# A change to a kernel

A Trainium2 kernel in raw Bass. Each change is traced through the code before it is run; then its result is given, and at the end why.

## The inputs

From the reference program:

~~~python
kernel_name = 'mk_cond_resid_d1_seqx_r4_586c96'
~~~

The reference program's inputs, by name, type and shape:

~~~text
x: float32 [128, 64, 1024]
cond_512: float32 [128, 128]
L0_cond_weights: float32 [4, 64, 64, 3]
L0_cond_biases: float32 [4, 64]
L0_cond_mod_w: float32 [4, 64, 128]
L0_cond_mod_b: float32 [4, 64]
~~~

## The kernel

This version passes the check below. Parts that the changes do not touch are left out, as marked.

~~~python
from contextlib import ExitStack
import concourse.bass as bass
from concourse import mybir
ALU = mybir.AluOpType
ACT = mybir.ActivationFunctionType
F32 = mybir.dt.float32
F32R = mybir.dt.float32r
B = 128
C = 64
NG = 4
NGR = B // NG
NC = NG * C
# ... lines 13 to 27 stand in the diff
ORDER = PROLOGUE + [x for b in range(B) for x in units_of(b)]
PLACE = {x: n for n, x in enumerate(ORDER)}
def build(nc, xin, xe, cw, a2, b1, q3, ed, wt, mwt, bb, st, eye, out):
    with ExitStack() as ctx:
        def sb(name, shape, dt=F32):
            return ctx.enter_context(nc.sbuf_tensor(name, shape, dt))
        def sem(name):
            return ctx.enter_context(nc.semaphore(name))
# ... lines 36 to 45 stand in the diff
        Q2f = sb("Q2f", [128, 3, NC])
        Q2h = sb("Q2h", [128, 3, NC], F32R)
        Q2l = sb("Q2l", [128, 2, NC], F32R)
        Q3f = sb("Q3f", [128, 2, NC])
        Q3h = sb("Q3h", [128, 2, NC], F32R)
        Q3l = sb("Q3l", [128, NC], F32R)
        ID = sb("ID", [128, NC])
        A2h = sb("A2h", [128, 512], F32R)
        A2l = sb("A2l", [128, 512], F32R)
        B1h = sb("B1h", [128, 6, 2, C], F32R)
        B1l = sb("B1l", [128, 6, 2, C], F32R)
        B1dh = sb("B1dh", [128, 3, 2, C], F32R)
        B1dl = sb("B1dl", [128, 3, 2, C], F32R)
        Ch = sb("Ch", [128, 4, 128], F32R)
# ... lines 60 to 67 stand in the diff
        AA = sb("AA", [128, 4, B])
        DD = sb("DD", [128, 4, B])
        RR = sb("RR", [128, 4, B])
        tmp = sb("tmp", [128, 4, B])
        kt = sb("kt", [128, B])
        D10 = sb("D10", [128, B])
        D10c = sb("D10c", [128, B])
        D21 = sb("D21", [128, B])
        D32 = sb("D32", [128, B])
        inv3 = sb("inv3", [128, B])
        b0z = sb("b0z", [128, B])
        cv = sb("cv", [128, B])
# ... lines 80 to 131 stand in the diff
            return eng.matmul(o, wl_, rh, start=False, stop=last)
        def lone_mm(eng, o, wh_, wl_, r, first, last):
            eng.matmul(o, wh_, r, start=first, stop=False)
            return eng.matmul(o, wl_, r, start=False, stop=last)
# ... lines 136 to 147 stand in the diff
            edge_at[(0, k)] = (0, k)
        for c in range(1, B // EC):
            for k in range(4):
                edge_at[(EC // NG * c - 5 + k, 3)] = (c, k)
        lo, hi = slice(0, 64), slice(64, 128)
# ... lines 153 to 202 stand in the diff
                sp.wait_ge(s_st[i], 16 * len(range(i, NQ, TR)))
        @block.tensor
        def _(pe):
            def conv(b):
# ... lines 207 to 225 stand in the diff
                if n >= NP:
                    pe.wait_ge(s_ce, n - NP + 1)
                def a_(o, p, d, first, last):
                    w = [t[:, 256 * p + 128 * d:256 * p + 128 * d + 128] for t in (A2h, A2l)]
                    if p == 0:
# ... lines 231 to 243 left out
                if u == 0:
                    pe.wait_ge(s_q3h, g + 1)
                    pe.wait_ge(s_q3l, 2 * g + 2)
# ... lines 247 to 250 left out
                    m = a_(o[0], 1, 1, True, True)
                elif u == 2:
                    pe.wait_ge(s_q2h, 2 * g + 2)
                    pe.wait_ge(s_q2l, 2 * g + 2)
                    b_(o[0], 0, 0, True, False)
# ... lines 256 to 261 stand in the diff
                    b_(o[0], 2, 1, False, False)
                    b_(o[0], 2, 2, False, True)
                    m = b_(o[1], 3, 2, True, True)
                elif u == 4:
                    pe.wait_ge(s_gh, 2 * g + 1)
                    pe.wait_ge(s_gl, 3 * g + 1)
# ... lines 268 to 270 left out
                elif u == 5:
                    pe.wait_ge(s_gh, 2 * g + 2)
                    pe.wait_ge(s_gl, 3 * g + 3)
# ... lines 274 to 280 left out
            def edge(c, k):
                pe.wait_ge(s_ed, 5 * c + k + 1)
# ... lines 283 to 289 left out
                elif k == 2:
                    for t in range(3):
                        m = pe.matmul(pe_[:, 0:10 * EC], E[:, 2, t, :], U[:, :, t:t + 10], start=t == 0, stop=t == 2)
                else:
                    for t in range(3):
                        m = pe.matmul(pe_[:, 0:4 * EC], E[:, 3, t, :], XB[:, :, t:t + 7:2], start=t == 0, stop=t == 2)
                m.then_inc(s_e, 1)
# ... lines 297 to 303 stand in the diff
            pe.wait_ge(s_sc, SC_SQ)
            for l in (0, 1, 3):
                m = pe.matmul(ps[:, l * 128:l * 128 + 128], WSQ[:, l, :], tmp[0:64, l, :], start=True, stop=True)
            m.then_inc(s_pp, 1)
# ... lines 308 to 317 stand in the diff
            pe.matmul(pe_[:, 0:128], WSM1[:].rearrange("p r i -> p (r i)"), tmp[0:64, 0, :], start=True, stop=True
                      ).then_inc(s_pp, 1)
            for x in PROLOGUE[9:]:
                unit(*x)
            pe.wait_ge(s_sc, SC_K2)
            pe.matmul(pe_[:, 0:128], WSM[:, 0, :], tmp[0:64, 1, :], start=True, stop=True).then_inc(s_pp, 1)
            pe.wait_ge(s_sc, SC_K3)
            pe.matmul(pe_[:, 0:128], WSM[:, 1, :], tmp[0:64, 3, :], start=True, stop=True).then_inc(s_pp, 1)
            for b in range(B):
                for x in units_of(b):
                    unit(*x)
                conv(b)
                if divmod(b, NG) in edge_at:
# ... lines 331 to 353 stand in the diff
                    act.wait_ge(s_c, cnt(g - 1, 1))
                act.copy(Q3h[:], Q3f[:]).then_inc(s_q3h, 1)
            def high(g, u):
                act.wait_ge(s_ce, cnt(g, u))
                if u < 2:
                    v = slice(0, 2) if u == 0 else slice(2, 3)
                    if g:
                        act.wait_ge(s_c, cnt(g - 1, 3))
                    act.copy(Q2h[:, v], Q2f[:, v]).then_inc(s_q2h, 1)
                elif u < 4:
                    v = slice(0, 2) if u == 2 else slice(2, 4)
                    if g:
                        act.wait_ge(s_c, cnt(g - 1, 6))
                    act.copy(Gh[:, v], Gf[:, v]).then_inc(s_gh, 1)
                else:
# ... lines 369 to 460 stand in the diff
                    pool.wait_ge(s_q2h, 2 * g + 1)
                    pool.tensor_tensor(Q2l[:], Q2f[:, 0:2], r32(Q2h[:, 0:2]), ALU.subtract).then_inc(s_q2l, 1)
# ... lines 463 to 469 stand in the diff
                    pool.tensor_tensor(Gl[:, 0:2], Gf[:, 0:2], r32(Gh[:, 0:2]), ALU.subtract).then_inc(s_gl, 1)
                elif u == 3:
# ... lines 472 to 513 stand in the diff
                    q3_low(g + 3)
                if b % Q == 1 and b > Q:
                    finish(b // Q - 1)
            finish(NQ - 1)
        @block.vector
        def _(dve):
            chain = [0]
            def link(ins):
                chain[0] += 1
                ins.then_inc(s_ch, 1)
                dve.wait_ge(s_ch, chain[0])
            def reached(ins):
                ins.then_inc(s_sc, 1)
            tt = dve.tensor_tensor
            bias = lambda l: BB[:, 0, l:l + 1]
# ... lines 529 to 534 stand in the diff
                src = pg[n % NP]
                two, lone = v3(src[:, :], 2), v3(src[:, 0:NC], 1)
                if u < 2:
                    if g:
                        dve.wait_ge(s_q2h, 2 * g - 1 + u)
                        dve.wait_ge(s_q2l, 2 * g - 1 + u)
                    if u == 0:
                        m = tt(v4(Q2f[:, 0:2]), two, bc2(gs(D21, g), 2, C), ALU.mult)
                    else:
                        m = tt(v4(Q2f[:, 2:3]), lone, bc2(gs(D21, g), 1, C), ALU.mult)
                elif u < 4:
                    if g:
                        dve.wait_ge(s_gh, 2 * g - 3 + u)
                        dve.wait_ge(s_gl, 3 * g - 2 if u == 2 else 3 * g)
# ... lines 549 to 570 stand in the diff
                if k == 0:
                    v = Y1[:, :, 0:7]
                    link(tt(v, pe_[:, 0:7 * EC].rearrange("p (b n) -> p b n", n=7), bc(b0z[:, cs], 7), ALU.add))
                    tt(ZE[lo, :, 1:8], v[lo], bc(D10[lo, cs], 7), ALU.mult)
                    tt(ZE[hi, :, 0:7], v[hi], bc(D10[hi, cs], 7), ALU.mult).then_inc(s_ed, 1)
                elif k == 1:
# ... lines 577 to 591 left out
                    m.then_inc(s_ed, 1)
                elif k == 2:
                    v = Y1[:, :, 0:10]
                    link(tt(v, pe_[:, 0:10 * EC].rearrange("p (b n) -> p b n", n=10), bc(DD[:, 2, cs], 10), ALU.mult))
                    for h, o in ((lo, 2), (hi, 0)):
                        m = dve.tensor_scalar(HH[h, :, o:o + 10], v[h], BB[h, 0, 2:3], None, ALU.add)
                    link(m)
# ... lines 599 to 605 stand in the diff
                    link(tt(v, pe_[:, 0:4 * EC].rearrange("p (b n) -> p b n", n=4), bc(DD[:, 3, cs], 4), ALU.mult))
                    for h, n, x in ((lo, 0, 1), (hi, 2, 4)):
                        for r, d in ((0, lo), (1, hi)):
                            m = dve.scalar_tensor_tensor(
                                out=EP[d, cs, n:n + 2], in0=v[h, :, r:r + 3:2], scalar=BB[h, 0, 3:4],
                                in1=XE[h, cs, x + r:x + r + 3:2], op0=ALU.add, op1=ALU.add)
                    m.then_inc(s_ed, 1)
            def newton(l):
                link(tt(tmp[:, l], RR[:, l], RR[:, l], ALU.mult))
                link(tt(tmp[:, l], tmp[:, l], AA[:, l], ALU.mult))
# ... lines 616 to 623 stand in the diff
            dve.wait_ge(s_pp, 1)
            link(tt(S[:], psv, bc(BB[:, 1, :], B), ALU.add))
            reached(tt(tmp[:, 2], S[:, 2], S[:, 2], ALU.mult))
            tt(tmp[:, 0:2], S[:, 0:2], S[:, 0:2], ALU.mult)
# ... lines 628 to 678 stand in the diff
            tt(WSM1[:], WSM1[:], w1(2), ALU.add)
            link(tt(WSM, WT[:, 2:4, 0], WT[:, 2:4, 1], ALU.add))
            tt(WSM, WSM, WT[:, 2:4, 2], ALU.add)
            reached(dve.tensor_scalar(tmp[:, 0], DD[:, 1], bias(0), None, ALU.mult))
# ... lines 683 to 685 left out
            dve.wait_ge(s_pp, 4)
# ... lines 687 to 692 left out
            dve.wait_ge(s_pp, 5)
            link(tt(kt[:], pe_[:, 0:128], DD[:, 2, :], ALU.mult))
            link(dve.tensor_scalar(kt[:], kt[:], bias(2), None, ALU.add))
            reached(tt(tmp[:, 3], kt[:], S[:, 3, :], ALU.mult))
            dve.wait_ge(s_pp, 6)
# ... lines 698 to 726 stand in the diff
        for r in range(2):
            for h in range(2):
                t = 2 * d + h - r
                if 0 <= t < 3: cw[r, :, d, h, :] = w[0, :, :, t]
                if 2 * d + h < 3: cw[r, :, 2 + d, h, :] = w[0, :, :, 2 * d + h]
    a2 = np.zeros((2, C, 8, C), f)
    for s in range(4):
        a2[:, :, 4 + s, :] = w[2, :, :, min(s, 2)]
# ... lines 735 to 744 stand in the diff
            q3[r, :, p, :] = w[3, :, :, min(2 * p + r, 2)].T
    ed = np.zeros((2, C, 4, 3, 2, C), f)
    for s in range(2):
        ed[s, :, :, :, s, :] = w.transpose(2, 0, 3, 1)
        ed[s, :, 1, :, s, :] = w[1].transpose(0, 2, 1)
    wt = w.transpose(2, 0, 3, 1)
    wt = np.stack([wt, wt], axis=3)
# ... lines 752 to 758 stand in the diff
_ORDER = ["xin", "xe", "cw", "a2", "b1", "q3", "ed", "wt", "mwt", "bb", "st", "eye"]
def kernel(x, cond_512, L0_cond_weights, L0_cond_biases, L0_cond_mod_w, L0_cond_mod_b):
    import numpy as np
    import concourse.bacc as bacc
    from concourse.bass_utils import run_bass_kernel_spmd
    d = layouts(*(np.asarray(a) for a in (x, cond_512, L0_cond_weights, L0_cond_biases, L0_cond_mod_w,
                                          L0_cond_mod_b)))
    nc = bacc.Bacc("TRN2", target_bir_lowering=False, num_devices=1)
    arrays = {f"in_{n}": d[n] for n in _ORDER}
    args = [nc.dram_tensor(f"in_{n}", d[n].shape, F32, kind="ExternalInput").ap() for n in _ORDER]
# ... lines 769 to 773 stand in the diff
~~~

## The check

Each version is built for the chip and then run in the instruction-level simulator with its race detector on. The run must end, and the outputs must be finite and agree with the reference within bounds. A version can fail by a data race, a semaphore race, a deadlock, NaN or inf, wrong values, a read of memory that it has not written, or a refusal by the build. The simulator fills memory that was never written with NaN and refuses most reads of bytes that still belong to an earlier tile. The race detector takes semaphore waits and drains, with what follows from them, as order. Queue order serves between TensorE's matmuls and transposes, except in the row-tile case below; on another engine it does not order a compute instruction's write after an earlier compute instruction's read, whatever the distance. It also counts as data races, when nothing orders them, two engines on one PSUM bank and 32-partition quadrant, reads included; two matmuls from different row tiles of one tiling mode into one bank and quadrant; and two Pool instructions in which different Q7 cores both read or both write the same 16 partitions, the cores being counted from each operand's start partition. A wait on an engine's compute instruction covers its earlier compute instructions. Most reads of SBUF or PSUM bytes last written under another tensor's name are refused, padding included.

## Change 1, to the kernel above

~~~diff
--- before.py
+++ after.py
@@ -13,15 +13,17 @@
 Q = 2
 NQ = B // Q
 L2 = 512
-XW = L2 + 4
+HW = L2 // 2 + 2
+XW = 3 * HW
 EC = 32
-XR = 4
-XH = 3
+XR = 3
+XH = 2
 TR = 3
 NP = 3
+ND = 5
 EPS = 1e-8 * (C * 9)
 PROLOGUE = [(0, 0), (0, 1), (0, 2), (0, 3), (1, 0), (1, 1), (0, 4), (0, 5), (0, 6), (1, 2), (1, 3)]
-SLOTS = [[(1, 4), (2, 0), (2, 1)], [(1, 5), (1, 6)], [(2, 2)], [(2, 3)]]
+SLOTS = [[(1, 4), (1, 5), (1, 6)], [(2, 0), (2, 1)], [(2, 2)], [(2, 3)]]
 def units_of(b):
     g, i = divmod(b, NG)
     return [(g + d, u) for d, u in SLOTS[i] if g + d < NGR]
@@ -36,10 +38,11 @@
         X = sb("X", [128, XR, Q, XW])
         xh = sb("xh", [128, XH, Q, XW], F32R)
         xl = sb("xl", [128, XH, Q, XW], F32R)
+        M = sb("M", [128, 2, 256])
         T = sb("T", [128, TR, Q, L2])
-        Wf = sb("Wf", [128, 5, NC])
-        Wh = sb("Wh", [128, 2, 5 * NG, 2, C], F32R)
-        Wl = sb("Wl", [128, 2, 5 * NG, 2, C], F32R)
+        Wf = sb("Wf", [128, 8, NC])
+        W = sb("W", [128, 2, 7, 2, 2, NC], F32R)
+        Wx = sb("Wx", [128, 2, NC], F32R)
         Gf = sb("Gf", [128, 4, NC])
         Gh = sb("Gh", [128, 4, NC], F32R)
         Gl = sb("Gl", [128, 3, NC], F32R)
@@ -60,8 +63,6 @@
         Cl = sb("Cl", [128, 4, 128], F32R)
         q3s = sb("q3s", [128, 2, C])
         E = sb("E", [128, 4, 3, 128])
-        MW = sb("MW", [128, 4, 128])
-        ST = sb("ST", [128, B])
         BB = sb("BB", [128, 2, 4])
         EYE = sb("EYE", [128, C])
         S = sb("S", [128, 4, B])
@@ -80,52 +81,58 @@
         one = sb("one", [128, 1])
         XE = sb("XE", [128, B, 9])
         EP = sb("EP", [128, B, 4])
-        XS = sb("XS", [128, EC, 9])
         ZE = sb("ZE", [128, EC, 8])
         Y = sb("Y", [128, EC, 14])
         U = sb("U", [128, EC, 12])
         HH = sb("HH", [128, EC, 12])
-        XB = sb("XB", [128, EC, 9])
-        Y1 = sb("Y1", [128, EC, 13])
-        Y2 = sb("Y2", [128, EC, 12]); PAD = sb("PAD", [128, 4900])
         WSM1 = sb("WSM1", [64, 2, C])
+        WS = sb("WS", [64, 768])
         b1s = sb("b1s", [128, 14, C])
-        A2f = sb("A2f", [128, 512])
-        Cf = sb("Cf", [128, 4, 128])
         Tw = T[0:64].rearrange("p s q k -> p (s q k)")
         WT = Tw[:, 0:1536].rearrange("p (l t m) -> p l t m", l=4, t=3)
         SQ = Tw[:, 1536:3072].rearrange("p (l t m) -> p l t m", l=4, t=3)
-        WSQ = X[0:64, XR - 1, 0, 0:512].rearrange("p (l m) -> p l m", l=4)
-        WSM = X[0:64, XR - 1, 1, 0:256].rearrange("p (l m) -> p l m", l=2)
-        b1p = Wf[:].rearrange("p v n -> p (v n)")
-        b1w = b1s[:].rearrange("p s i -> p (s i)")
+        WSQ = WS[:, 0:512].rearrange("p (l m) -> p l m", l=4)
+        WSM = WS[:, 512:768].rearrange("p (l m) -> p l m", l=2)
+        flat = lambda t, a, e: t[:].rearrange("p a b -> p (a b)")[:, a:e]
+        MW = flat(Gf, 0, 512).rearrange("p (l m) -> p l m", l=4)
+        ST = flat(Gf, 512, 512 + B)
+        b1p = flat(Wf, 0, 14 * C)
+        A2f = flat(Wf, 1024, 1536)
+        Cf = flat(Wf, 1536, 2048).rearrange("p (d m) -> p d m", d=4)
+        b1w = flat(b1s, 0, 14 * C)
+        XS = flat(b1s, 0, 9 * EC).rearrange("p (b n) -> p b n", n=9)
+        XB = flat(b1s, 9 * EC, 18 * EC).rearrange("p (b n) -> p b n", n=9)
+        Y1 = flat(AA, 0, 13 * EC).rearrange("p (b n) -> p b n", n=13)
+        Y2 = flat(RR, 0, 12 * EC).rearrange("p (b n) -> p b n", n=12)
         def psum(name):
             return ctx.enter_context(nc.psum_tensor(name, [128, 512], F32))
         po = [psum("po0"), psum("po1")]
         pg = [psum(f"pg{i}") for i in range(NP)]
         pe_ = psum("pe")
-        ps = psum("ps")
+        pb = [psum("pm0"), psum("pm1")]
+        pm = [p[:, 0:256] for p in pb]
+        ps = pb[1]
         s_in = {n: sem("i_" + n) for n in ("mwt", "st", "bb", "wt", "q3", "a2", "cw", "b1", "ed", "xe", "eye")}
         s_x = [sem(f"x{i}") for i in range(XR)]
         s_st = [sem(f"st{i}") for i in range(TR)]
         s_w = [sem("w0"), sem("w1")]
-        s_xh, s_xl = sem("xh"), sem("xl")
+        s_ab, s_xh, s_xl, s_mm, s_m, s_ws = sem("ab"), sem("xh"), sem("xl"), sem("mm"), sem("m"), sem("ws")
         s_o, s_t, s_fin = sem("o"), sem("t"), sem("fin")
         s_c, s_ce = sem("c"), sem("ce")
         s_q3f, s_q3h, s_q3l = sem("q3f"), sem("q3h"), sem("q3l")
         s_q2h, s_q2l, s_gh, s_gl, s_wh, s_wl = (sem(n) for n in ("q2h", "q2l", "gh", "gl", "wh", "wl"))
         s_id = sem("id")
         s_e, s_ed = sem("e"), sem("ed")
-        s_a2 = sem("a2l")
-        s_pp, s_ch, s_one, s_ms, s_sq, s_sc, s_k0, s_b1 = (
-            sem(n) for n in ("pp", "ch", "one", "ms", "sq", "sc", "k0", "b1"))
-        SC_SQ2, SC_A2, SC_SQ, SC_A, SC_D, SC_K1, SC_K2, SC_K3, SC_CV = range(1, 10)
-        K_A2, K_C, K_B1, K_B1D = 1, 2, 4, 8
+        s_a2, s_cl = sem("a2l"), sem("cl")
+        s_pp, s_ch, s_one, s_ms, s_sq, s_sc, s_k0, s_b1, s_bs = (
+            sem(n) for n in ("pp", "ch", "one", "ms", "sq", "sc", "k0", "b1", "bs"))
+        SC_SQ2, SC_A2, SC_SQ, SC_D32, SC_A, SC_D, SC_K1, SC_K2, SC_K3, SC_CV = range(1, 11)
+        K_A2, K_C, K_B1, K_B1D = 1, 2, 3, 4
         r32 = lambda ap: ap.bitcast(F32)
         def bc(ap, n):
             return ap.unsqueeze(2).to_broadcast([ap.shape[0], ap.shape[1], n])
         def bc2(ap, v, n):
-            return ap.unsqueeze(1).unsqueeze(3).to_broadcast([ap.shape[0], v, ap.shape[1], n])
+            return ap.unsqueeze(1).unsqueeze(2).to_broadcast([ap.shape[0], v, n, ap.shape[1]])
         def split_mm(eng, o, wh_, wl_, rh, rl, first, last):
             eng.matmul(o, wh_, rh, start=first, stop=False)
             eng.matmul(o, wh_, rl, start=False, stop=False)
@@ -136,12 +143,9 @@
         def lone_low(eng, h, f):
             return eng.tensor_tensor(h, f, r32(h), ALU.subtract)
         gs = lambda ap, g: ap[:, g * NG:(g + 1) * NG]
-        v3 = lambda ap, v: ap.rearrange("p (v b o) -> p v b o", v=v, b=NG)
-        v4 = lambda ap: ap.rearrange("p v (b o) -> p v b o", b=NG)
-        def wv(t, g, v):
-            if t is Wf:
-                return t[:, v].rearrange("p v (b o) -> p (v b) o", b=NG)
-            return t[:, g % 2, v.start * NG:v.stop * NG, 0, :]
+        v3 = lambda ap, v: ap.rearrange("p (v o b) -> p v o b", v=v, b=NG)
+        v4 = lambda ap: ap.rearrange("p v (o b) -> p v o b", b=NG)
+        q3b = lambda: q3s[:].unsqueeze(3).to_broadcast([128, 2, C, NG])
         cnt = lambda g, u: PLACE[g, u] + 1
         edge_at = {}
         for k in range(4):
@@ -153,50 +157,50 @@
         block = ctx.enter_context(nc.Block())
         @block.sync
         def _(sp):
-            for n, dst, src in (("mwt", MW[:], mwt.rearrange("p (l m) -> p l m", l=4)),
+            for n, dst, src in (("mwt", MW, mwt.rearrange("p (l m) -> p l m", l=4)),
+                                ("b1", b1w[:, 2 * C:6 * C], b1),
                                 ("bb", BB[:], bb.rearrange("p (k l) -> p k l", k=2)),
-                                ("b1", b1w, b1),
                                 ("q3", q3s[:], q3.rearrange("p (k o) -> p k o", k=2)),
                                 ("eye", EYE[:], eye)):
                 sp.dma_start(dst, src).then_inc(s_in[n], 16)
             def load(n):
                 if n >= XR:
                     sp.wait_ge(s_xl, n - XR + 1)
-                sp.dma_start(X[:, n % XR], xin[n * Q:(n + 1) * Q].rearrange("b p k -> p b k")
+                sp.dma_start(X[:, n % XR, :, 0:2 * HW], xin[n * Q:(n + 1) * Q].rearrange("b p k -> p b k")
                              ).then_inc(s_x[n % XR], 16)
             def store(n):
                 sp.wait_ge(s_fin, n + 1)
                 sp.dma_start(out[n * Q:(n + 1) * Q].rearrange("b p k -> p b k"), T[:, n % TR]
                              ).then_inc(s_st[n % TR], 16)
             def cross(g, part):
-                sp.wait_ge(s_wh, 2 * g + part + 1)
-                sp.wait_ge(s_wl, 2 * g + part + 1)
-                a, e = (0, 2) if part == 0 else (2, 5)
-                f = min(e, 4)
-                for t in (Wh, Wl):
-                    w = r32(t[:, g % 2])
-                    sp.dma_start(w[hi, a * NG:e * NG, 1, :], w[lo, a * NG:e * NG, 0, :]).then_inc(s_w[g % 2], 16)
-                    sp.dma_start(w[lo, (a + 1) * NG:(f + 1) * NG, 1, :], w[hi, a * NG:f * NG, 0, :]
-                                 ).then_inc(s_w[g % 2], 16)
-            for n in range(XR - 1):
+                w = r32(W[:, g % 2])
+                if part == 0:
+                    sp.wait_ge(s_wh, 4 * g + 2)
+                    sp.wait_ge(s_wl, 4 * g + 2)
+                    sp.dma_start(w[hi, 0:5, :, 1], w[lo, 0:5, :, 0]).then_inc(s_w[g % 2], 16)
+                    sp.dma_start(w[lo, 1:5, :, 1], w[hi, 0:4, :, 0]).then_inc(s_w[g % 2], 16)
+                    sp.dma_start(w[lo, 5, :, 1], w[hi, 0, :, 0]).then_inc(s_w[g % 2], 16)
+                else:
+                    sp.wait_ge(s_wh, 4 * g + 4)
+                    sp.wait_ge(s_wl, 4 * g + 4)
+                    sp.dma_start(w[hi, 5:7, :, 1], w[lo, 5:7, :, 0]).then_inc(s_w[g % 2], 16)
+                    sp.dma_start(w[lo, 6, :, 1], r32(Wx[hi])).then_inc(s_w[g % 2], 16)
+            for n in range(XR):
                 load(n)
             sp.dma_start(XE[:], xe).then_inc(s_in["xe"], 16)
             cross(0, 0)
             cross(0, 1)
-            sp.wait_ge(s_sc, SC_CV)
-            load(XR - 1)
             for g in range(NGR):
                 n = NG // Q * g
                 if n + XR < NQ:
                     load(n + XR)
+                if n:
+                    store(n - 1)
                 if g + 1 < NGR:
                     cross(g + 1, 0)
-                if n:
-                    store(n - 1)
+                    cross(g + 1, 1)
                 if n + 1 + XR < NQ:
                     load(n + 1 + XR)
-                if g + 1 < NGR:
-                    cross(g + 1, 1)
                 store(n)
             store(NQ - 1)
             for i in range(TR):
@@ -207,19 +211,25 @@
                 g, i = divmod(b, NG)
                 n, q = divmod(b, Q)
                 if i == 0:
-                    pe.wait_ge(s_wh, 2 * g + 2)
-                    pe.wait_ge(s_wl, 2 * g + 2)
-                    pe.wait_ge(s_w[g % 2], 8 * 16 * (g // 2 + 1))
+                    pe.wait_ge(s_wh, 4 * g + 4)
+                    pe.wait_ge(s_wl, 4 * g + 4)
+                    pe.wait_ge(s_w[g % 2], 16 * ND * (g // 2 + 1))
                 if q == 0:
                     pe.wait_ge(s_xh, n + 1)
                     pe.wait_ge(s_xl, n + 1)
+                def part(o, blocks, x):
+                    for j, v in enumerate(blocks):
+                        w = [W[:, g % 2, v, t].rearrange("p r (o b) -> p (r o) b", b=NG)[:, :, i] for t in range(2)]
+                        m = split_mm(pe, o, w[0], w[1], *[t[:, n % XH, q, x + j:x + j + 256] for t in (xh, xl)],
+                                     j == 0, j == len(blocks) - 1)
+                    return m
+                if b >= 2:
+                    pe.wait_ge(s_m, b - 1)
+                part(pm[b % 2], (5, 6, 4), HW).then_inc(s_mm, 1)
                 if b >= 2:
                     pe.wait_ge(s_t, b - 1)
-                for j in range(5):
-                    w = [t[:, g % 2, j * NG + i].rearrange("p r o -> p (r o)") for t in (Wh, Wl)]
-                    m = split_mm(pe, po[b % 2][:, :], w[0], w[1], xh[:, n % XH, q, j:j + L2], xl[:, n % XH, q, j:j + L2],
-                                 j == 0, j == 4)
-                m.then_inc(s_o, 1)
+                part(po[b % 2][:, 0:256], (0, 2, 4), 0)
+                part(po[b % 2][:, 256:512], (1, 3), 2 * HW).then_inc(s_o, 1)
             def unit(g, u):
                 n = PLACE[g, u]
                 o = [pg[n % NP][:, 0:NC], pg[n % NP][:, NC:2 * NC]]
@@ -256,6 +266,8 @@
                     b_(o[0], 0, 1, False, True)
                     b_(o[1], 1, 0, True, False)
                     b_(o[1], 1, 1, False, False)
+                    if g == 0:
+                        pe.wait_ge(s_b1, 2)
                     m = b_(o[1], 1, 2, False, True)
                 elif u == 3:
                     b_(o[0], 2, 0, True, False)
@@ -297,7 +309,7 @@
             for n in ("mwt", "st"):
                 pe.wait_ge(s_in[n], 16)
             for l in range(4):
-                m = pe.matmul(ps[:, l * 128:l * 128 + 128], MW[:, l, :], ST[:, :], start=True, stop=True)
+                m = pe.matmul(ps[:, l * 128:l * 128 + 128], MW[:, l, :], ST, start=True, stop=True)
             m.then_inc(s_pp, 1)
             pe.wait_ge(s_sc, SC_SQ2)
             pe.matmul(ps[:, 256:384], WSQ[:, 2, :], tmp[0:64, 2, :], start=True, stop=True).then_inc(s_pp, 1)
@@ -308,10 +320,10 @@
             pe.wait_ge(s_a2, 1)
             for x in PROLOGUE[:2]:
                 unit(*x)
-            pe.wait_ge(s_b1, 8)
+            pe.wait_ge(s_b1, 1)
             for x in PROLOGUE[2:6]:
                 unit(*x)
-            pe.wait_ge(s_sc, SC_D)
+            pe.wait_ge(s_cl, 1)
             for x in PROLOGUE[6:9]:
                 unit(*x)
             pe.wait_ge(s_sc, SC_K1)
@@ -331,23 +343,21 @@
                     edge(*edge_at[divmod(b, NG)])
         @block.scalar
         def _(act):
-            for n, dst, src in (("st", ST[:], st),
-                                ("wt", WT, wt.rearrange("p (l t m) -> p l t m", l=4, t=3)),
-                                ("a2", A2f[:], a2), ("cw", Cf[:], cw.rearrange("p (d m) -> p d m", d=4)),
+            for n, dst, src in (("st", ST, st), ("wt", WT, wt.rearrange("p (l t m) -> p l t m", l=4, t=3)),
+                                ("a2", A2f, a2), ("cw", Cf, cw.rearrange("p (d m) -> p d m", d=4)),
                                 ("ed", E[:], ed.rearrange("p (l t m) -> p l t m", l=4, t=3))):
                 act.dma_start(dst, src).then_inc(s_in[n], 16)
             def x_high(n):
-                act.wait_ge(s_x[n % XR], 16 * (n // XR + 1))
+                act.wait_ge(s_ab, 2 * n + 2)
                 if n >= XH:
                     act.wait_ge(s_o, Q * (n - XH + 1))
                 act.copy(xh[:, n % XH], X[:, n % XR]).then_inc(s_xh, 1)
-            def t_out(b):
-                n = b // Q
-                act.wait_ge(s_o, b + 1)
-                if b % Q == 0 and n >= TR:
-                    act.wait_ge(s_st[n % TR], 16 * (n // TR))
-                act.activation(T[:, n % TR, b % Q], po[b % 2][:, :], ACT.Identity,
-                               bias=cv[:, b:b + 1], scale=DD[:, 3, b:b + 1]).then_inc(s_t, 1)
+            def m_out(b):
+                act.wait_ge(s_mm, b + 1)
+                if b >= 2:
+                    act.wait_ge(s_t, b - 1)
+                act.activation(M[:, b % 2, :], pm[b % 2], ACT.Identity,
+                               bias=cv[:, b:b + 1], scale=DD[:, 3, b:b + 1]).then_inc(s_m, 1)
             def q3_high(g):
                 act.wait_ge(s_q3f, g + 1)
                 if g:
@@ -369,92 +379,97 @@
                     v = slice(0, 2) if u == 4 else slice(2, 5)
                     if g >= 2:
                         act.wait_ge(s_o, NG * (g - 1))
-                    act.copy(wv(Wh, g, v), wv(Wf, g, v)).then_inc(s_wh, 1)
+                    act.copy(W[:, g % 2, v, 0, 0], Wf[:, v]).then_inc(s_wh, 1)
+            def sums_high(g):
+                act.wait_ge(s_ws, 2 * g + 1)
+                act.copy(W[:, g % 2, 5:7, 0, 0], Wf[:, 5:7]).then_inc(s_wh, 1)
+                act.wait_ge(s_ws, 2 * g + 2)
+                if g:
+                    act.wait_ge(s_w[(g - 1) % 2], 16 * ND * ((g - 1) // 2 + 1))
+                act.copy(Wx[:, 0], Wf[:, 7]).then_inc(s_wh, 1)
             act.wait_ge(s_one, 1)
             act.activation(one[:], one[:], ACT.Sqrt)
             act.wait_ge(s_in["wt"], 16)
+            act.activation(SQ[:, 2], WT[:, 2], ACT.Square).then_inc(s_sq, 1)
             act.activation(SQ[:, 0:2], WT[:, 0:2], ACT.Square)
             act.activation(SQ[:, 3], WT[:, 3], ACT.Square).then_inc(s_sq, 1)
             act.wait_ge(s_in["a2"], 16)
-            act.copy(A2h[:], A2f[:]).then_inc(s_k0, 1)
+            act.copy(A2h[:], A2f).then_inc(s_k0, 1)
             act.wait_ge(s_in["cw"], 16)
-            act.copy(Ch[:], Cf[:]).then_inc(s_k0, 1)
+            act.copy(Ch[:], Cf).then_inc(s_k0, 1)
             act.wait_ge(s_sc, SC_A2)
             act.activation(RR[:, 2, :], AA[:, 2, :], ACT.Sqrt).then_inc(s_sq, 1)
+            act.wait_ge(s_bs, 6)
+            act.copy(B1h[:, :, 0, :], b1s[:, 0:11:2, :])
+            act.copy(B1h[:, :, 1, :], b1s[:, 2:13:2, :]).then_inc(s_k0, 1)
             q3_high(0)
             act.wait_ge(s_sc, SC_A)
             act.activation(RR[:, 0:2, :], AA[:, 0:2, :], ACT.Sqrt)
             act.activation(RR[:, 3, :], AA[:, 3, :], ACT.Sqrt).then_inc(s_sq, 1)
-            act.wait_ge(s_b1, 6)
-            for h in range(2):
-                act.copy(B1h[:, :, h, :], b1s[:, 2 * h:2 * h + 11:2, :]).then_inc(s_k0, 1)
-            for h in range(2):
-                for r in range(2):
-                    a, p = 2 + 2 * h + r, slice(64 * r, 64 * r + 64)
+            for r in range(2):
+                p = slice(64 * r, 64 * r + 64)
+                for h in range(2):
+                    a = 2 + 2 * h + r
                     act.copy(B1dh[p, 0:2, h, :], b1s[p, a:a + 5:4, :])
-                    act.copy(B1dh[p, 2, h, :], b1s[p, 10 + r, :]).then_inc(s_k0, 1)
+                m = act.copy(B1dh[p, 2, :, :], b1s[p, 10 + r, :].unsqueeze(1).to_broadcast([64, 2, C]))
+            m.then_inc(s_k0, 1)
             high(0, 0)
             high(0, 1)
+            q3_high(1)
             x_high(0)
             high(0, 2)
-            q3_high(1)
             high(0, 3)
             high(1, 0)
             high(1, 1)
             high(0, 4)
             high(0, 6)
-            x_high(1)
+            sums_high(0)
+            q3_high(2)
             high(1, 2)
             high(1, 3)
-            q3_high(2)
+            x_high(1)
+            act.wait_ge(s_sc, SC_CV)
             for b in range(B):
                 g, i = divmod(b, NG)
-                if b == 0:
-                    act.wait_ge(s_sc, SC_CV)
-                else:
-                    t_out(b - 1)
-                if b % Q == 0 and b // Q + 2 < NQ:
-                    x_high(b // Q + 2)
+                if b % Q == 0 and b and b // Q + 1 < NQ:
+                    x_high(b // Q + 1)
                 for x in units_of(b):
                     if x[1] != 5:
                         high(*x)
+                m_out(b)
+                if i == 0 and g + 1 < NGR:
+                    sums_high(g + 1)
                 if i == 3 and g + 3 < NGR:
                     q3_high(g + 3)
-            t_out(B - 1)
         @block.gpsimd
         def _(pool):
             pool.memset(one[:], 1.0).then_inc(s_one, 1)
+            pool.memset(b1w[:, 0:2 * C], 0.0)
+            pool.memset(b1w[:, 6 * C:14 * C], 0.0)
+            pool.memset(b1p, 0.0).then_inc(s_ms, 1)
             for d in range(2):
-                pool.memset(r32(Wh[0:64, d, 0:NG, 1, :]), 0.0)
-                pool.memset(r32(Wl[0:64, d, 0:NG, 1, :]), 0.0)
-            pool.memset(b1p[:, 0:14 * C], 0.0)
+                pool.memset(r32(W[lo, d, 0, :, 1]), 0.0)
             for t in (ZE, Y, U, HH):
-                last = pool.memset(t[:], 0.0)
-            last.then_inc(s_ms, 1)
-            pool.wait_ge(s_ms, 1)
-            pool.wait_ge(s_in["b1"], 16)
-            src, dst = b1w, b1p
-            for n in range(1, 7):
-                a, e = 2 * C, (6 + n) * C
-                pool.tensor_tensor(dst[:, a:e], src[:, a:e], src[:, a - C:e - C], ALU.add).then_inc(s_b1, 1)
-                pool.wait_ge(s_b1, n)
-                src, dst = dst, src
-            pool.wait_ge(s_k0, K_B1)
-            for h in range(2):
-                m = pool.tensor_tensor(B1l[:, :, h, :], b1s[:, 2 * h:2 * h + 11:2, :], r32(B1h[:, :, h, :]),
-                                       ALU.subtract)
-            m.then_inc(s_b1, 1)
+                m = pool.memset(t[:], 0.0)
+            m.then_inc(s_ms, 1)
+            pool.wait_ge(s_ms, 2)
+            def x_parts(n):
+                pool.wait_ge(s_x[n % XR], 16 * (n // XR + 1))
+                x = X[:, n % XR]
+                pool.tensor_tensor(x[:, :, 2 * HW:3 * HW], x[:, :, 1:HW + 1], x[:, :, HW:2 * HW], ALU.subtract
+                                   ).then_inc(s_ab, 1)
+                pool.wait_ge(s_ab, 2 * n + 1)
+                pool.tensor_tensor(x[:, :, 0:HW], x[:, :, 0:HW], x[:, :, HW:2 * HW], ALU.subtract).then_inc(s_ab, 1)
             def q3_full(g):
                 if g:
                     pool.wait_ge(s_q3h, g)
                     pool.wait_ge(s_q3l, 2 * g)
-                pool.tensor_tensor(v4(Q3f[:]), q3s[:].unsqueeze(2).to_broadcast([128, 2, NG, C]),
-                                   bc2(gs(D32, g), 2, C), ALU.mult).then_inc(s_q3f, 1)
+                pool.tensor_tensor(v4(Q3f[:]), q3b(), bc2(gs(D32, g), 2, C), ALU.mult).then_inc(s_q3f, 1)
             def q3_low(g):
                 pool.wait_ge(s_q3h, g + 1)
                 pool.tensor_tensor(Q3l[:], Q3f[:, 0, :], r32(Q3h[:, 0, :]), ALU.subtract).then_inc(s_q3l, 1)
                 pool.wait_ge(s_q3l, 2 * g + 1)
-                lone_low(pool, Q3h[64:128, 1, :], Q3f[64:128, 1, :]).then_inc(s_q3l, 1)
+                lone_low(pool, Q3h[hi, 1, :], Q3f[hi, 1, :]).then_inc(s_q3l, 1)
                 pool.wait_ge(s_q3l, 2 * g + 2)
             def low(g, u):
                 if u == 0:
@@ -463,7 +478,7 @@
                 elif u == 1:
                     pool.wait_ge(s_q2h, 2 * g + 2)
                     pool.wait_ge(s_q2l, 2 * g + 1)
-                    lone_low(pool, Q2h[64:128, 2, :], Q2f[64:128, 2, :]).then_inc(s_q2l, 1)
+                    lone_low(pool, Q2h[hi, 2, :], Q2f[hi, 2, :]).then_inc(s_q2l, 1)
                     pool.wait_ge(s_q2l, 2 * g + 2)
                 elif u == 2:
                     pool.wait_ge(s_gh, 2 * g + 1)
@@ -472,42 +487,54 @@
                     pool.wait_ge(s_gh, 2 * g + 2)
                     pool.tensor_tensor(Gl[:, 2], Gf[:, 2], r32(Gh[:, 2]), ALU.subtract).then_inc(s_gl, 1)
                     pool.wait_ge(s_gl, 3 * g + 2)
-                    lone_low(pool, Gh[64:128, 3, :], Gf[64:128, 3, :]).then_inc(s_gl, 1)
+                    lone_low(pool, Gh[hi, 3, :], Gf[hi, 3, :]).then_inc(s_gl, 1)
                     pool.wait_ge(s_gl, 3 * g + 3)
             def identity(g):
                 if g:
                     pool.wait_ge(s_ce, cnt(g - 1, 5))
-                pool.tensor_tensor(ID[:].rearrange("p (b o) -> p b o", b=NG), EYE[:].unsqueeze(1).to_broadcast([128, NG, C]),
-                                   bc(inv3[:, g * NG:(g + 1) * NG], C), ALU.mult).then_inc(s_id, 1)
+                pool.tensor_tensor(ID[:].rearrange("p (o b) -> p o b", b=NG), EYE[:].unsqueeze(2).to_broadcast([128, C, NG]),
+                                   gs(inv3, g).unsqueeze(1).to_broadcast([128, C, NG]), ALU.mult).then_inc(s_id, 1)
+            def sums(g):
+                pool.wait_ge(s_ce, cnt(g, 5))
+                if g:
+                    pool.wait_ge(s_wh, 4 * g)
+                    pool.wait_ge(s_wl, 4 * g)
+                pool.tensor_tensor(Wf[:, 5:7], Wf[:, 0:4:2], Wf[:, 1:4:2], ALU.add).then_inc(s_ws, 1)
+                pool.tensor_tensor(Wf[:, 7], Wf[:, 1], Wf[:, 2], ALU.add).then_inc(s_ws, 1)
             def finish(n):
                 pool.wait_ge(s_t, Q * (n + 1))
                 pool.wait_ge(s_ed, 5 * (n * Q // EC) + 5)
                 e = T[:, n % TR, :, :]
-                pool.tensor_copy(e[:, :, 0:2], EP[:, n * Q:(n + 1) * Q, 0:2])
-                pool.tensor_copy(e[:, :, L2 - 2:L2], EP[:, n * Q:(n + 1) * Q, 2:4]).then_inc(s_fin, 1)
-            q3_low(0)
-            low(0, 0)
-            low(0, 1)
+                pool.tensor_copy(e[:, :, 0:257:256], EP[:, n * Q:(n + 1) * Q, 0:2])
+                pool.tensor_copy(e[:, :, 255:512:256], EP[:, n * Q:(n + 1) * Q, 2:4]).then_inc(s_fin, 1)
+            pool.wait_ge(s_k0, K_C)
+            pool.tensor_tensor(Cl[:], Cf, r32(Ch[:]), ALU.subtract).then_inc(s_cl, 1)
+            x_parts(0)
+            pool.wait_ge(s_sc, SC_D32)
             q3_full(1)
             q3_low(1)
-            low(0, 2)
-            low(0, 3)
             pool.wait_ge(s_sc, SC_D)
             pool.wait_ge(s_in["eye"], 16)
             identity(0)
             low(1, 0)
             low(1, 1)
+            sums(0)
             q3_full(2)
             q3_low(2)
             low(1, 2)
             low(1, 3)
+            x_parts(1)
+            x_parts(2)
             for b in range(B):
                 g, i = divmod(b, NG)
                 if i == 0 and g + 1 < NGR:
                     identity(g + 1)
+                    sums(g + 1)
                 for x in units_of(b):
                     if x[1] < 4:
                         low(*x)
+                if b % Q == 0 and b and b // Q + 2 < NQ:
+                    x_parts(b // Q + 2)
                 if i == 2 and g + 3 < NGR:
                     q3_full(g + 3)
                 if i == 3 and g + 3 < NGR:
@@ -529,6 +556,17 @@
             def x_low(n):
                 dve.wait_ge(s_xh, n + 1)
                 tt(xl[:, n % XH], X[:, n % XR], r32(xh[:, n % XH]), ALU.subtract).then_inc(s_xl, 1)
+            def t_out(b):
+                n, q = divmod(b, Q)
+                dve.wait_ge(s_m, b + 1)
+                dve.wait_ge(s_o, b + 1)
+                if q == 0 and n >= TR:
+                    dve.wait_ge(s_st[n % TR], 16 * (n // TR))
+                dve.scalar_tensor_tensor(out=T[:, n % TR, q].rearrange("p (e k) -> p e k", e=2),
+                                         in0=po[b % 2][:, :].rearrange("p (e k) -> p e k", e=2),
+                                         scalar=DD[:, 3, b:b + 1],
+                                         in1=M[:, b % 2, :].unsqueeze(1).to_broadcast([128, 2, 256]),
+                                         op0=ALU.mult, op1=ALU.add).then_inc(s_t, 1)
             def full(g, u):
                 n = PLACE[g, u]
                 dve.wait_ge(s_c, n + 1)
@@ -549,22 +587,28 @@
                     m = tt(v4(Gf[:, 2 * u - 4:2 * u - 2]), two, bc2(gs(D10c, g), 2, C), ALU.mult)
                 elif u < 6:
                     if g:
-                        dve.wait_ge(s_wh, 2 * g - 5 + u)
+                        dve.wait_ge(s_wh, 4 * g)
+                        dve.wait_ge(s_ws, 2 * g)
                     m = tt(v4(Wf[:, 2 * u - 8:2 * u - 6]), two, bc2(gs(S[:, 0], g), 2, C), ALU.mult)
                     if u == 5:
                         link(m)
                         dve.wait_ge(s_id, g + 1)
-                        m = tt(Wf[0:64, 2], Wf[0:64, 2], ID[0:64], ALU.add)
+                        m = tt(Wf[lo, 2], Wf[lo, 2], ID[lo], ALU.add)
                 else:
                     m = tt(v4(Wf[:, 4:5]), lone, bc2(gs(S[:, 0], g), 1, C), ALU.mult)
                 m.then_inc(s_ce, 1)
             def w_low(g, part):
                 v = slice(0, 2) if part == 0 else slice(2, 5)
-                dve.wait_ge(s_wh, 2 * g + part + 1)
-                tt(wv(Wl, g, v), wv(Wf, g, v), r32(wv(Wh, g, v)), ALU.subtract).then_inc(s_wl, 1)
+                dve.wait_ge(s_wh, 4 * g + part + 1)
+                tt(W[:, g % 2, v, 1, 0], Wf[:, v], r32(W[:, g % 2, v, 0, 0]), ALU.subtract).then_inc(s_wl, 1)
+            def sums_low(g):
+                dve.wait_ge(s_wh, 4 * g + 3)
+                tt(W[:, g % 2, 5:7, 1, 0], Wf[:, 5:7], r32(W[:, g % 2, 5:7, 0, 0]), ALU.subtract).then_inc(s_wl, 1)
+                dve.wait_ge(s_wh, 4 * g + 4)
+                tt(Wx[hi, 1], Wf[hi, 7], r32(Wx[hi, 0]), ALU.subtract).then_inc(s_wl, 1)
             def edge_in(c):
                 cs = slice(c * EC, (c + 1) * EC)
-                tt(XS[:], XE[:, cs, :], bc(S[:, 0, cs], 9), ALU.mult).then_inc(s_ed, 1)
+                tt(XS, XE[:, cs, :], bc(S[:, 0, cs], 9), ALU.mult).then_inc(s_ed, 1)
             def edge(c, k):
                 cs = slice(c * EC, (c + 1) * EC)
                 dve.wait_ge(s_e, 4 * c + k + 1)
@@ -599,7 +643,7 @@
                     link(tt(Y1[:, :, 0:11], HH[:, :, 1:12], HH[:, :, 0:11], ALU.add))
                     link(tt(Y2[:, :, 0:10], Y1[:, :, 1:11], Y1[:, :, 0:10], ALU.add))
                     link(tt(Y1[:, :, 0:9], Y2[:, :, 1:10], Y2[:, :, 0:9], ALU.add))
-                    dve.scalar_tensor_tensor(out=XB[:], in0=Y1[:, :, 0:9], scalar=0.125, in1=bc(S[:, 3, cs], 9),
+                    dve.scalar_tensor_tensor(out=XB, in0=Y1[:, :, 0:9], scalar=0.125, in1=bc(S[:, 3, cs], 9),
                                              op0=ALU.mult, op1=ALU.mult).then_inc(s_ed, 1)
                 else:
                     v = Y1[:, :, 0:4]
@@ -616,8 +660,15 @@
                 link(dve.tensor_scalar(tmp[:, l], tmp[:, l], -0.5, 1.5, ALU.mult, ALU.add))
                 link(tt(DD[:, l], tmp[:, l], RR[:, l], ALU.mult))
             psv = ps[:, :].rearrange("p (l b) -> p l b", l=4)
-            dve.wait_ge(s_in["wt"], 16)
-            link(tt(SQ[:, 2], WT[:, 2], WT[:, 2], ALU.mult))
+            dve.wait_ge(s_in["b1"], 16)
+            dve.wait_ge(s_ms, 1)
+            src, dst = b1w, b1p
+            for n in range(1, 7):
+                a, e = 2 * C, (6 + n) * C
+                tt(dst[:, a:e], src[:, a:e], src[:, a - C:e - C], ALU.add).then_inc(s_bs, 1)
+                dve.wait_ge(s_bs, n)
+                src, dst = dst, src
+            dve.wait_ge(s_sq, 1)
             link(tt(WSQ[:, 2, :], SQ[:, 2, 0], SQ[:, 2, 1], ALU.add))
             tt(WSQ[:, 2, :], WSQ[:, 2, :], SQ[:, 2, 2], ALU.add)
             dve.wait_ge(s_in["bb"], 16)
@@ -628,51 +679,69 @@
             tt(tmp[:, 3], S[:, 3], S[:, 3], ALU.mult)
             dve.wait_ge(s_pp, 2)
             reached(dve.tensor_scalar(AA[:, 2], psv[:, 2], EPS, None, ALU.add))
-            dve.wait_ge(s_sq, 1)
+            dve.wait_ge(s_sq, 2)
             tt(WSQ[:, 0:2], SQ[:, 0:2, 0], SQ[:, 0:2, 1], ALU.add)
             link(tt(WSQ[:, 3], SQ[:, 3, 0], SQ[:, 3, 1], ALU.add))
             tt(WSQ[:, 0:2], WSQ[:, 0:2], SQ[:, 0:2, 2], ALU.add)
             reached(tt(WSQ[:, 3], WSQ[:, 3], SQ[:, 3, 2], ALU.add))
-            dve.wait_ge(s_sq, 2)
+            tt(D21[:], S[:, 1], S[:, 2], ALU.mult)
+            dve.wait_ge(s_sq, 3)
             link(dve.reciprocal(RR[:, 2], RR[:, 2]))
             newton(slice(2, 3))
-            link(tt(D32[:], DD[:, 2], S[:, 3], ALU.mult))
+            reached(tt(D32[:], DD[:, 2], S[:, 3], ALU.mult))
+            dve.wait_ge(s_sc, SC_D32)
             dve.wait_ge(s_in["q3"], 16)
-            tt(v4(Q3f[:]), q3s[:].unsqueeze(2).to_broadcast([128, 2, NG, C]), bc2(gs(D32, 0), 2, C), ALU.mult
-               ).then_inc(s_q3f, 1)
-            dve.wait_ge(s_k0, K_C)
-            tt(A2l[:], A2f[:], r32(A2h[:]), ALU.subtract).then_inc(s_a2, 1)
-            tt(Cl[:], Cf[:], r32(Ch[:]), ALU.subtract)
-            link(tt(D21[:], S[:, 1], S[:, 2], ALU.mult))
+            tt(v4(Q3f[:]), q3b(), bc2(gs(D32, 0), 2, C), ALU.mult).then_inc(s_q3f, 1)
+            dve.wait_ge(s_k0, K_A2)
+            tt(A2l[:], A2f, r32(A2h[:]), ALU.subtract).then_inc(s_a2, 1)
+            dve.wait_ge(s_q3h, 1)
+            tt(Q3l[:], Q3f[:, 0, :], r32(Q3h[:, 0, :]), ALU.subtract).then_inc(s_q3l, 1)
+            lone_low(dve, Q3h[hi, 1, :], Q3f[hi, 1, :]).then_inc(s_q3l, 1)
             dve.wait_ge(s_pp, 3)
             dve.tensor_scalar(AA[:, 0:2], psv[:, 0:2], EPS, None, ALU.add)
             reached(dve.tensor_scalar(AA[:, 3], psv[:, 3], EPS, None, ALU.add))
+            dve.wait_ge(s_k0, K_B1)
+            tt(B1l[:, :, 0, :], b1s[:, 0:11:2, :], r32(B1h[:, :, 0, :]), ALU.subtract)
+            tt(B1l[:, :, 1, :], b1s[:, 2:13:2, :], r32(B1h[:, :, 1, :]), ALU.subtract).then_inc(s_b1, 1)
             full(0, 0)
             full(0, 1)
             dve.wait_ge(s_k0, K_B1D)
-            for h in range(2):
-                for r in range(2):
-                    a, p = 2 + 2 * h + r, slice(64 * r, 64 * r + 64)
+            for r in range(2):
+                p = slice(64 * r, 64 * r + 64)
+                for h in range(2):
+                    a = 2 + 2 * h + r
                     tt(B1dl[p, 0:2, h, :], b1s[p, a:a + 5:4, :], r32(B1dh[p, 0:2, h, :]), ALU.subtract)
-                    m = tt(B1dl[p, 2, h, :], b1s[p, 10 + r, :], r32(B1dh[p, 2, h, :]), ALU.subtract)
+                m = tt(B1dl[p, 2, :, :], b1s[p, 10 + r, :].unsqueeze(1).to_broadcast([64, 2, C]), r32(B1dh[p, 2, :, :]),
+                       ALU.subtract)
             m.then_inc(s_b1, 1)
-            dve.wait_ge(s_sq, 3)
-            link(dve.reciprocal(RR[:], RR[:]))
+            dve.wait_ge(s_q2h, 1)
+            tt(Q2l[:], Q2f[:, 0:2], r32(Q2h[:, 0:2]), ALU.subtract).then_inc(s_q2l, 1)
+            dve.wait_ge(s_q2h, 2)
+            lone_low(dve, Q2h[hi, 2, :], Q2f[hi, 2, :]).then_inc(s_q2l, 1)
+            dve.wait_ge(s_sq, 4)
+            link(dve.reciprocal(RR[:, 0:2], RR[:, 0:2]))
             newton(slice(0, 2))
             link(dve.scalar_tensor_tensor(out=D10c[:], in0=DD[:, 0], scalar=1.0 / 32.0, in1=DD[:, 1],
                                           op0=ALU.mult, op1=ALU.mult))
             full(0, 2)
+            full(0, 3)
+            dve.wait_ge(s_gh, 1)
+            tt(Gl[:, 0:2], Gf[:, 0:2], r32(Gh[:, 0:2]), ALU.subtract).then_inc(s_gl, 1)
+            dve.wait_ge(s_gh, 2)
+            tt(Gl[:, 2], Gf[:, 2], r32(Gh[:, 2]), ALU.subtract).then_inc(s_gl, 1)
+            lone_low(dve, Gh[hi, 3, :], Gf[hi, 3, :]).then_inc(s_gl, 1)
+            link(dve.reciprocal(RR[:, 3], RR[:, 3]))
             newton(slice(3, 4))
             reached(tt(inv3[:], AA[:, 3], DD[:, 3], ALU.mult))
-            full(0, 3)
             full(1, 0)
             full(1, 1)
-            x_low(0)
             full(0, 4)
-            w_low(0, 0)
             full(0, 5)
             full(0, 6)
+            w_low(0, 0)
             w_low(0, 1)
+            x_low(0)
+            sums_low(0)
             dve.wait_ge(s_in["ed"], 16)
             w1 = lambda t: E[0:64, 1, t, 0:64].unsqueeze(1).to_broadcast([64, 2, C])
             link(tt(WSM1[:], w1(0), w1(1), ALU.add))
@@ -698,29 +767,32 @@
             link(tt(cv[:], pe_[:, 0:128], DD[:, 3, :], ALU.mult))
             reached(dve.tensor_scalar(cv[:], cv[:], bias(3), None, ALU.add))
             dve.wait_ge(s_in["xe"], 16)
-            dve.wait_ge(s_ms, 1)
+            dve.wait_ge(s_ms, 2)
             edge_in(0)
             for b in range(B):
                 g, i = divmod(b, NG)
-                if b % Q == 0 and b // Q + 2 < NQ:
-                    x_low(b // Q + 2)
+                if b:
+                    t_out(b - 1)
                 for x in units_of(b):
                     full(*x)
+                if b % Q == 0 and b and b // Q + 1 < NQ:
+                    x_low(b // Q + 1)
                 if i == 0 and g + 1 < NGR:
                     w_low(g + 1, 0)
-                if i == 1 and g + 1 < NGR:
                     w_low(g + 1, 1)
+                    sums_low(g + 1)
                 if (g, i) in edge_at:
                     c, k = edge_at[g, i]
                     edge(c, k)
                     if k == 3 and c + 1 < B // EC:
                         edge_in(c + 1)
+            t_out(B - 1)
 def layouts(x, cond_512, w, bia, mw, mb):
     import numpy as np
     f = np.float32
     B, C, L = x.shape
     xp = np.zeros((B, C, L + 8), f); xp[:, :, 4:L + 4] = x
-    xin = np.ascontiguousarray(xp.reshape(B, C, L // 2 + 4, 2).transpose(0, 3, 1, 2)).reshape(B, 128, L // 2 + 4)
+    xin = np.ascontiguousarray(xp.reshape(B, C, HW, 2, 2).transpose(0, 4, 1, 3, 2)).reshape(B, 128, 2 * HW)
     xe = np.concatenate([xp[:, :, 3:12], xp[:, :, L - 4:L + 5]], axis=1).transpose(1, 0, 2)
     cw = np.zeros((2, C, 4, 2, C), f)
     for d in range(2):
@@ -735,10 +807,10 @@
     for s in range(4):
         for r in range(2):
             if 0 <= s - r < 3: a2[r, :, s, :] = w[2, :, :, s - r]
-    b1 = np.zeros((2, C, 14, C), f)
-    for s in range(-2, 12):
+    b1 = np.zeros((2, C, 4, C), f)
+    for s in range(4):
         for r in range(2):
-            if 0 <= s - r < 3: b1[r, :, s + 2, :] = w[1, :, :, 2 - (s - r)].T
+            if 0 <= s - r < 3: b1[r, :, s, :] = w[1, :, :, 2 - (s - r)].T
     q3 = np.zeros((2, C, 2, C), f)
     for p in range(2):
         for r in range(2):
@@ -752,7 +824,7 @@
     mwt = np.stack([mw.transpose(2, 0, 1)] * 2, axis=2)
     bb = np.stack([bia.T, mb.T], axis=1)
     bb = np.concatenate([bb, bb], axis=0)
-    out = dict(xin=xin, xe=xe, cw=cw.reshape(128, 512), a2=a2.reshape(128, 512), b1=b1.reshape(128, 14 * 64),
+    out = dict(xin=xin, xe=xe, cw=cw.reshape(128, 512), a2=a2.reshape(128, 512), b1=b1.reshape(128, 4 * 64),
                q3=q3.reshape(128, 128), ed=ed.reshape(128, 12 * 128), wt=wt.reshape(64, 12 * 128),
                mwt=mwt.reshape(128, 512), bb=bb.reshape(128, 8), st=cond_512.T, eye=np.eye(128, C, dtype=f))
     return {k: np.ascontiguousarray(v) for k, v in out.items()}
@@ -769,5 +841,5 @@
     out = nc.dram_tensor("out_0", (B, 128, L2), F32, kind="ExternalOutput").ap()
     build(nc, *args, out)
     r = run_bass_kernel_spmd(nc, [arrays], core_ids=[0])
-    o = r.results[0]["out_0"].reshape(B, 2, C, L2).transpose(0, 2, 3, 1).reshape(B, C, 2 * L2)
+    o = r.results[0]["out_0"].reshape(B, 2, C, 2, L2 // 2).transpose(0, 2, 4, 3, 1).reshape(B, C, 2 * L2)
     return np.ascontiguousarray(o)
~~~

### Trace

1. Hunks in order.
- Constants: HW=258, XW=774, XR=3, XH=2, ND=5, new SLOTS.
- SBUF: M, W, Wx, WS new; Wf grows to 8 rows; MW and ST alias Gf; b1p, A2f, Cf alias Wf; XS, XB alias b1s; Y1, Y2 alias AA, RR.
- PSUM: pm0, pm1 new; ps = pb[1].
- Semaphores s_ab, s_mm, s_m, s_ws, s_cl, s_bs new; SC_D32 inserted; K_* = 1..4; layouts become (o b).
- SP: partial b1 load, load into 0:516, cross with 3+2 DMAs.
- PE: conv in three parts; waits on s_b1, s_cl.
- ACT: x_high on s_ab, m_out, sums_high, reordered prologue.
- Pool: memsets, x_parts, sums, Cl, new finish columns.
- DVE: t_out, sums_low, b1 chain, group-0 low parts, split reciprocal.
- Host layouts of xin, b1, output.

2. Space per partition in bytes. X 3·2·774·4=18576; xh, xl 24768; M 2048; T 12288; Wf 8192; W 57344; Wx 2048; Gf, Gh, Gl 11264; Q2*, Q3*, ID 14336; A2h/l 4096; B1* 9216; Ch, Cl 4096; q3s, E, BB, EYE 6944; S to tmp 10240; eight [128,B] tiles 4096; XE, EP 6656; ZE, Y, U, HH 5888; WSM1, WS, b1s 7168. About 204.4 KiB. The Trainium skill, SBUF — State Buffer, gives about 208 KiB usable, so the sum matters: exactly 209264, plus 4 for `one`, 209268 against about 212,800. It fits by about 3,500 bytes. PSUM: 2+3+1+2 = 8 banks, full.

3. Aliases in Wf. b1p is columns 0:896, A2f 1024:1536 (rows 4,5), Cf 1536:2048 (rows 6,7). full(0,4) writes rows 0:2 on DVE; the chain's b1p reads were closed by `dve.wait_ge(s_bs, n)`. full(0,6) writes row 4 after the A2l read; DVE has since waited on its own later links, and on s_k0 for ACT's read. sums(0) writes rows 5:8 after `pool.wait_ge(s_ce, cnt(g, 5))`. Is Pool's own Cf read ordered first? x_parts(0) waits `s_ab, 1` on a later Pool instruction, which covers it.

4. Gf alias. full(0,2) overwrites MW and ST; DVE waited `s_pp, 1` after those matmuls. XS and XB in b1s: edge_in(0) follows the DVE wait on K_B1D and later links. Y1 and Y2 in AA, RR: the last reads (newton, inv3, b0z) precede later links; ACT's Sqrt is covered by `s_sq, 4`. All stay under one tensor name.

5. The b1 chain. The DMA fills 128:384, Pool zeroes 0:128 and 384:896, disjoint. n=1 reads 64:448; n=6 writes b1w 128:768. ACT waits `s_bs, 6`; B1h reads slots up to 12 (to column 832), all written. Pool's memsets reach ACT through DVE's `s_ms, 1`.

6. Counts. s_k0: A2h 1, Ch 2, B1h 3, B1dh 4, matching K. s_sq: 1, 2, 3 (RR2), 4. s_sc: tmp2, AA2, WSQ3, D32, AA3, inv3 give 1 to 6 = SC_D; tmp0 gives 7. s_b1: 1 then 2. Unit (0,2) uses b_ with second index 2 only behind `s_b1, 2`; the body of b_ is left out.

7. Group-0 lows on DVE. `tt(Q3l...)` reads Q3h[:,0]; lone_low works on Q3h[hi,1]: disjoint. Q2h rows 0:2 against [hi,2], Gh row 2 against [hi,3]: disjoint too. Pool q3_full(1) waits s_q3h 1, s_q3l 2 before rewriting Q3f. Does q3_high(1) overwrite Q3h too early? It waits `s_c, cnt(0,1)`.

8. Prologue progress. ACT stalls at SC_A (needs s_pp 3, which PE gives after SC_SQ, before `s_a2`). q3_high(1) needs Pool past K_C, x_parts(0), SC_D32. PE unit (1,0), n=4, waits s_ce 2 and s_q3l 4. DVE full(0,5) needs s_id 1, given after SC_D, which DVE reached earlier. sums(0) needs s_ce 8 after low(1,1), which needs ACT high(1,1), after full(1,1). No cycle.

9. s_wh per group: high 4, high 6, two in sums_high: 4g+1..4g+4. s_wl: four likewise. For g=1: ACT at b=0 does high(1,4), high(1,6), m_out(0), sums_high(1); DVE waits 5, 6, 7, 8. full(1,4) waits s_wh 4, s_ws 2. high(g,6) waits cnt(g,6), covering full(g,5). The DVE rewrite of Wf after its own w_low(g-1) reads: full(g,4) follows t_out waits on s_m, and m_out follows high(g,0/1); for g=1, links in the WSM section follow sums_low(0). For g=2 at b=4: ACT high(3,..) is not it; high(2,0) at b=1 waits s_ce cnt(2,0), a DVE instruction after w_low(1,·) at b=0; t_out(3) waits s_m 4, after that. Ordered.

10. W slot reuse, g=2. ACT writes W[:,0] after `s_o, 4`. DVE w_low follows via s_wh; cross via s_wh, s_wl. Coverage of r=1: hi 0:5 and 5:7; lo 0 by memset, 1:5, 5, 6. Complete. s_w: five DMAs per group, waits at 80·(g//2+1), full counts. Can cross(2) increments precede PE's wait for 80? They follow s_o 4, after that wait. ACT's wait on s_w[1] 80 in sums_high(2) precedes s_wh 16 for cross(3); cross(3,0) needs s_wh 14, issued later on ACT.

11. Wx. ACT rewrites it after the s_w wait, which follows s_wl 4g, so DVE's read is covered; DVE's write follows `s_wh, 4g+4`. The DMA `w[lo, 6, :, 1]` [64,2,256] matches Wx[hi].

12. X. x_parts writes 516:774 from 1:259 and 258:516, then waits 2n+1. Two reads in different Pool instructions start at partition 0, same cores. ACT waits 2n+2. load(n+3) waits s_xl n+1, which covers all readers. x_low(1): the prologue prints only x_low(0), and the loop starts with `b and`, so b=2 gives x_low(2). Lines 683–692 are left out; the old code had the same printed gap with its loop starting at x_low(2), and the new loop also starts at 2, so the counts agree with it. xh slot: x_high(2) at b=2 waits s_o 2. Deadlock? conv(1) needs nothing from ACT at b=2; conv(2) needs x(1). DVE at b=2: t_out(1), full(2,2), x_low(2). Fine.

13. PSUM. pm[1] shares ps: conv(1) writes it, DVE's psv reads precede x_low(0). PE waits s_m b-1 before pm, s_t b-1 before po. Two groups in one po bank run in sequence; start clears bits, not data (the Trainium skill, PSUM — Partial Sum Buffer). Matmul columns: HW+2+256=516, 2HW+1+256=773, within range. t_out has one PSUM input. M: m_out waits s_t b-1. T slot 0 after WT reads: DVE's are closed by links, ACT's by DVE's waits on s_sq. The stationary operand strides by 4 elements, f32r; its legality is the open build question, and the Trainium skill does not say.

14. SP order at g: load, store(n-1), cross(g+1). For g=1: store(1) needs finish(1), Pool at b=5, after sums(2) at b=4, needs s_t 4. cross(2) follows; conv(8) needs it. load(5) waits s_xl 3 (b=2). load(6) waits s_xl 4 (b=4). Pool x_parts(3) at b=2 needs load(3), first in g=0. x_parts(4) at b=4 needs load(4), after cross(1). No cycle. finish(0) needs s_ed 5 from edges at b=0..3; Pool does it at b=3, and PE's edges need only DVE.

15. Values. Even output po0 = W0(A0−B0)+W2(A1−B1)+W4(A2−B2); m = (W0+W1)B0+(W2+W3)B1+W4B2. Sum: W0A0+W1B0+W2A1+W3B1+W4A2, correct. Odd: W1(A1−B0)+W3(A2−B1)+m gives W0B0+W1A1+W2B1+W3A2+W4B2, correct. Block 5, lo r=1 takes hi block 0 (block 0 there is zero); block 6 takes Wf1+Wf2, the shifted sum. finish columns 0, 256, 255, 511 match positions 0, 1, 510, 511.

16. Forecast. No certain fault was found. The riskiest new access is the rewrite of Wx against the cross DMA, closed by `act.wait_ge(s_w[(g - 1) % 2], ...)`. Residual risk lies in the strided f32r stationary operand, the margin of about 3,500 bytes and the left-out lines. A pass is expected.

Verdict before the run: it passes the check (chance of passing: 62 in 100).

### Result

The version passed the check. It also gave the right result on a Trainium2 chip.

## Why change 1 passed

A near version failed with a data race:

~~~text
PsumBankConflict: PSUM bank conflict (core 0): PE WRITE(ps) and the earlier Activation READ(ps) both use PSUM bank 7, partitions 0-31, and nothing orders them: the earlier instruction is Activation instruction #42 and engine PE is only synchronized with Activation instructions through #39.
Prior Instruction I-6583 : ACT Activation wait:S[mm]>=1 out=[dt.float32@M_set:[[512, 128], [1, 256]]] in=[dt.float32@ps_set:[[512, 128], [1, 256]], dt.float32@cv_set:[[128, 128], [1, 1]], dt.float32@DD_set+384:[[512, 128], [1, 1]], 0] func=ActivationFunctionType.Identity  update:S[m]++1
[cut]
~~~

From that version to this one:

~~~diff
--- before.py
+++ after.py
@@ -20,5 +20,5 @@
 XH = 2
 TR = 3
-NP = 4
+NP = 3
 ND = 5
 EPS = 1e-8 * (C * 9)
@@ -110,6 +110,7 @@
         pg = [psum(f"pg{i}") for i in range(NP)]
         pe_ = psum("pe")
-        ps = psum("ps")
-        pm = [ps[:, 0:256], ps[:, 256:512]]
+        pb = [psum("pm0"), psum("pm1")]
+        pm = [p[:, 0:256] for p in pb]
+        ps = pb[1]
         s_in = {n: sem("i_" + n) for n in ("mwt", "st", "bb", "wt", "q3", "a2", "cw", "b1", "ed", "xe", "eye")}
         s_x = [sem(f"x{i}") for i in range(XR)]
~~~

The tightest place is the new accumulator `pm`. conv(b) writes `pm[b % 2]` on PE while `m_out(b - 1)` may still be reading the other slot on ScalarE. The only guard, `pe.wait_ge(s_m, b - 1)` for b >= 2, covers m_out up to b − 2, and conv(1) has no s_m wait at all. The Trainium skill, PSUM — Partial Sum Buffer, states the deciding rule: two engines on one bank and quadrant collide even at different addresses.

`pb = [psum("pm0"), psum("pm1")]` keeps it right. Each slot is its own [128, 512] fp32 bank, so for b >= 2 the last reader of the bank being written is m_out(b − 2), which the wait covers. conv(1) writes the bank that DVE read earlier as `psv`; those reads precede x_low(0), on which PE has waited in conv(0). The banks total 2+3+1+2 = 8 with `NP = 3`.

The near version used `NP = 4` (2+4+1+1 = 8) and `pm = [ps[:, 0:256], ps[:, 256:512]]`, two halves of one bank. Its message names bank 7 and I-6583, an Activation waiting on `S[mm]>=1` and writing M, which is m_out(0). The PE write is not printed; it is likely conv(1) into `ps[:, 256:512]`. Message and skill page agree. A chip run of that version: not run.

The trace in hindsight. Step 4 has a false statement: full(0,2) writes Gf rows 0:2, which hold only MW. ST lies in columns 512:640, row 2, which full(0,3) overwrites. That write also follows DVE's wait on `s_pp, 1`, so the conclusion of the step stands. 

Steps 2 and 13 decided it: two banks for pm0 and pm1, and "PE waits s_m b-1 before pm". Step 13 never asked what separates conv(b) from m_out(b − 1); only the separate banks do. Step 16 ranked the Wx rewrite riskiest instead.

The sum 209268 recounts correctly. Step 13 checked "T slot 0" only; WT and SQ span all three slots.

Steps 6 (body of `b_`), 12 (x_low(1)) and 14 (PE's `edge`) rested on left-out lines. The passed check and the chip run settle these doubts, the SBUF fit and the stride-4 f32r stationary operand.

To carry over. When a change double-buffers a matmul output in PSUM and the PE wait reaches only the reader two trips back, check that each slot is a whole bank of its own. Two column ranges of one bank and quadrant still collide between engines.
